# A change to a kernel

A Trainium2 kernel in raw Bass. Each change is traced through the code before it is run; then its result is given, and at the end why.

## The inputs

The reference program's inputs, by name, type and shape:

~~~text
L0_attn_x: float32 [1, 4096, 256]
L0_attn_w_in_local: float32 [768, 256]
L0_attn_b_in_local: float32 [768]
L0_attn_w_out_local: float32 [256, 256]
L0_attn_b_out_local: float32 [256]
L0_attn_w_in_global: float32 [768, 256]
L0_attn_b_in_global: float32 [768]
L0_attn_w_out_global: float32 [256, 256]
L0_attn_b_out_global: float32 [256]
L0_ffn_gate_weight: float32 [32, 256]
L0_ffn_e_score_correction_bias: float32 [32]
L0_ffn_experts_gate_up: float32 [32, 256, 256]
L0_ffn_experts_down: float32 [32, 256, 128]
L0_ffn_shared_gate_w: float32 [256, 256]
L0_ffn_shared_up_w: float32 [256, 256]
L0_ffn_shared_down_w: float32 [256, 256]
~~~

## The kernel

This version passes the check below. Parts that the changes do not touch are left out, as marked.

~~~python
from contextlib import ExitStack
import numpy as np
import concourse.bass as bass
from concourse import mybir
F32 = mybir.dt.float32
I32 = mybir.dt.int32
U32 = mybir.dt.uint32
ALU = mybir.AluOpType
ACT = mybir.ActivationFunctionType
X_AXIS = mybir.AxisListType.X
P = 128
D = 256
KC = D // P
T = 4096
NT = T // P
E = 32
I = 128
# ... lines 18 to 24 left out
SEG = 64
NSEG = T // SEG
HL, HDL = 8, 32
HG, HDG = 4, 64
EPS = 1e-5
ROW = D + 2 * E
COL_W, COL_DEST = D, D + E
CAP = P + T
NOWHERE = 2 * T * TOPK
WHOLE = T * TOPK // P
MIXED = E // 2
# ... lines 36 to 41 stand in the diff
    eng.wait_ge(sem, value)
def by_pairs(eng, n, body):
    body(0, 0)
    body(1, 1)
    with eng.Fori(1, n // 2) as pair:
        body(pair * 2, 0)
        body(pair * 2 + 1, 1)
def visits(i, r, n, per):
    return per * (i // n) if isinstance(i, int) else i * (per // n) - (per // n) * r
def exists(i):
    return not isinstance(i, int) or 0 <= i < NT
def pair_exists(p):
    return not isinstance(p, int) or 0 <= p < NT // 2
def pairs_by_two(eng, body, last):
    body(0, 0)
    body(1, 1)
    with eng.Fori(1, NT // 4 - 1) as g:
        body(g * 2, 0)
        body(g * 2 + 1, 1)
    for p in range(NT // 2 - 2, last):
        body(p, p % 2)
# ... lines 63 to 67 left out
    def did(self, ins):
        ins.then_inc(self.sem, 1)
        self.n += 1
    def sync(self):
        self.eng.wait_ge(self.sem, self.base + self.n)
    def then(self, ins):
        self.did(ins)
        self.sync()
def build(nc, x_in, gate_t, gate_bias, wgu_in, wdn_in, wsg_in, wsu_in, wsd_in,
          wi_l, bi_l, wo_l, bo_l, wi_g, bi_g, wo_g, bo_g, out):
    ctx = ExitStack()
    with ctx:
        def sb(name, shape, dt=F32):
            return ctx.enter_context(nc.sbuf_tensor(name, shape, dt))
        def sem(name):
            return ctx.enter_context(nc.semaphore(name))
        rows_dram = nc.dram_tensor("dispatch_rows", [E * CAP, ROW], F32).ap()
# ... lines 85 to 95 left out
        bil = sb("bil", [P, 3 * KC])
        big = sb("big", [P, 3 * KC])
        bout = sb("bout", [P, 2, D])
        gbias = sb("gbias", [P, E])
        ident = sb("ident", [P, P])
        ones = sb("ones", [P, P])
        before = sb("before", [P, P])
# ... lines 103 to 108 stand in the diff
        iota_blk = sb("iota_blk", [P, 2])
        tok6 = sb("tok6", [P, NT])
        magic = sb("magic", [P, 1])
        padt = sb("padt", [P, ROW])
        xres = sb("xres", [P, NT, D])
        mv = sb("mv", [P, NT, 2])
        rstd = sb("rstd", [P, NT])
# ... lines 116 to 131 left out
        nth = sb("nth", [P, 2, E])
        sel = sb("sel", [P, 3, E])
# ... lines 134 to 144 left out
        blk = sb("blk", [P, 4, ROW])
        rows = blk
# ... lines 147 to 177 left out
        more_rows = flat[:, E * E + 4 * P:E * E + 4 * P + 4 * ROW].rearrange("p (q r) -> p q r", q=4)
# ... lines 179 to 187 left out
        def upper_down(m):
            k = m % DOWNS
            if k >= 10:
                return (xn2, red[:])[k - 10]
# ... lines 192 to 194 left out
        at = [0]
# ... lines 196 to 202 left out
        xn2 = sb("xn2", [P, D])[:]
        kt = sb("kt", [P, 2, 2 * P])[:]
        qt = [t[:].rearrange("p j s -> p (j s)").rearrange("p (m n) -> p m n", m=2) for t in (hsh, ssg)]
        ssub = share(HL, SEG)
        pt = share(HL, SEG)
# ... lines 208 to 216 left out
        seg_qk = yb[:, 0, :].rearrange("p (m s) -> p m s", m=4)
        seg_sub = yb[:, 1:3, :].rearrange("p a (h s) -> p (a h) s", h=HG)
        seg_pt = yb[:, 3, :].rearrange("p (h s) -> p h s", h=HG)
        seg_max = sb("seg_max", [NSEG, HG])
# ... lines 221 to 233 stand in the diff
        sums_of = [(ans[:, 0, 0:4 * D], ans[:, 0, 4 * D:]), (ans[:, 1, 0:4 * D], ans[:, 1, 4 * D:]),
                   (yb[:].rearrange("p k d -> p (k d)"), vv[:].rearrange("p k d -> p (k d)"))]
        bvb = hsh[:].rearrange("p j s -> p (j s)")[:, 0:2 * KC * NSEG].rearrange("p (k s) -> p k s", k=2 * KC)
        ps = ctx.enter_context(nc.psum_tensor("ps", [P, 8, 512], F32))
# ... lines 238 to 247 left out
        pstep = sem("pool_step")
        block = ctx.enter_context(nc.Block())
        taken = sem("pool_taken")
        class RouteSems:
            def __init__(self, n):
# ... lines 253 to 259 left out
                self.sel = s("rt_sel")
# ... lines 261 to 298 left out
        class CombineSems:
            def __init__(self, n):
# ... lines 301 to 310 left out
                self.sum = s("cb_sum")
                self.out = s("cb_out")
        class SumSems:
            def __init__(self):
                s = lambda name: sem(f"{name}_0")
                self.ans = [[s(f"cs_ans{part}_{j}") for j in range(3)] for part in range(2)]
                self.four = s("cs_four")
                self.pair = s("cs_pair")
                self.own = s("cs_own")
                self.sum = s("cs_sum")
        R = [RouteSems(n) for n in range(2)]
        X = [ExpertSems(n) for n in range(2)]
        C0, C1 = SumSems(), CombineSems(1)
        m_w = sem("mean_weights")
        row_b = sem("row_biases")
        row_v = sem("row_vector")
        row_p = sem("row_tensor")
        g_v = sem("glob_vector")
# ... lines 329 to 332 left out
        a_xn = sem("at_xn")
        a_passed = sem("at_passed")
        a_xt = sem("at_xt")
# ... lines 336 to 341 left out
        a_max = sem("at_max")
# ... lines 343 to 368 left out
        def load_dense(sp):
            for dst, src in ((wil, wi_l), (wol, wo_l), (wig, wi_g), (wog, wo_g)):
                sp.dma_start(dst[:], src.rearrange("(c p) d -> p c d", p=P)).then_inc(ld_small, 16)
            with nc.allow_non_contiguous_dma(reason="biases to partitions, once"):
                sp.dma_start(bil[:], bi_l.rearrange("(c p) -> p c", p=P)).then_inc(ld_small, 16)
# ... lines 374 to 377 left out
        def load_experts(sp, p):
# ... lines 379 to 381 left out
            for k in range(2):
                sp.dma_start(rows_dram[bass.ds(p * (2 * CAP) + k * CAP, P), :], padt[:]).then_inc(padded, 16)
# ... lines 384 to 402 left out
        def sp_experts(sp, r, s):
# ... lines 404 to 417 left out
            def load(n, q, m=None):
# ... lines 419 to 422 left out
                sp.dma_start(block_rows(q), rows_dram[bass.ds(at_, P), :]).then_inc(s.ld[q], 16)
            def load_mixed(m):
                n = WHOLE + m
                freed(n)
                for k in range(2):
                    sp.dma_start(block_rows(n % LOADS)[k * SEG:(k + 1) * SEG, :],
                                 rows_dram[bass.ds(row_of(ahead[2 * m + k]), SEG), :]).then_inc(s.ld[n % LOADS], 16)
# ... lines 430 to 432 left out
            def fetch_upper(m):
                sp.reg_load(upper_of(m), itab[0:1, bass.ds(WHOLE + 2 * m + 1, 1)])
            def load_down(m):
# ... lines 436 to 438 left out
                sp.dma_start(upper_down(m), wdn_in[:, bass.ds(e * D, D)]).then_inc(s.downs[m // DOWNS][0], 16)
# ... lines 440 to 459 left out
        def sp_sum(sp, x, s):
# ... lines 461 to 463 left out
            for i in range(NT):
                j = i % 3
                positive(sp, s.four, i - 2)
# ... lines 467 to 479 left out
        def sp_combine(sp, x, s):
# ... lines 481 to 483 left out
            def store(a, b):
                sp.wait_ge(s.sum, b)
# ... lines 486 to 510 left out
        def make_consts(pool):
            st = Steps(pool, pstep)
            st.did(pool.memset(ones[:], 1.0))
            st.did(pool.memset(sel[:, 2, :], 0.0))
            st.did(pool.memset(gmax[:, :, NG:], FILLER))
            st.did(pool.memset(msk[:, :, E:], FILLER))
# ... lines 517 to 522 stand in the diff
            pool.affine_select(out=before[:], in_=ones[:], compare_op=ALU.is_gt, fill=0.0, base=0,
                               pattern=[[1, P]], channel_multiplier=-1).then_inc(consts, 1)
            for g in range(2):
                st.then(pool.memset(share_of[g * SEG:(g + 1) * SEG, g:g + 1], 1.0 / SEG))
            pool.sem_inc(consts, 1)
# ... lines 528 to 532 left out
            iota(iota_thr[:], [[P, E]], SEG, 0)
            iota(iota_blk[:], [[P, 2]], 0, 1)
            iota(tok6[:], [[TOPK * P, NT]], -1, TOPK)
            iota(magic[:], [[0, 1]], MAGIC, 0)
        N_CONST = 9
        def pool_route_fours(pool, s):
            def pair(p, q0):
# ... lines 540 to 542 left out
                for m in range(2 * TOPK):
                    if m == 4 and pair_exists(p + 2) and not (isinstance(p, int) and p == 0):
                        pool.wait_ge(s.xn, p * 2 + 6)
                        pool.sem_inc(s.take, 1)
                    if m == 8 and pair_exists(p + 1):
                        pool.wait_ge(s.sel, p + 2)
                        pool.sem_inc(s.take, 1)
                    q, k = q0 + m // TOPK, m % TOPK
                    pool.indirect_dma_start(
                        out=rows_dram, out_offset=bass.IndirectOffsetOnAxis(ap=idx[:, q, k:k + 1], axis=0),
                        in_=rows[:, q, :], in_offset=None).then_inc(s.scat[q], 16)
            pairs_by_two(pool, lambda p, k: pair(p, 2 * k), NT // 2)
        def pool_route_paced(pool, s):
            def step_of(i, k):
                return ((a_s, i + 1), (a_o, i), (a_qk, i + 3), (a_out, i), (a_v, i + 2), (a_pt, i + 1))[k]
            def pair(p, q0):
# ... lines 559 to 561 left out
                for t in range(2):
                    i = p * 2 + (6 + t)
                    for k in range(TOPK):
                        if exists(i):
                            event, value = step_of(i, k)
                            if not isinstance(value, int) or value <= NT:
# ... lines 568 to 570 left out
                        pool.indirect_dma_start(
                            out=rows_dram, out_offset=bass.IndirectOffsetOnAxis(ap=idx[:, q, k:k + 1], axis=0),
                            in_=rows[:, q, :], in_offset=None).then_inc(s.scat[q], 16)
# ... lines 574 to 578 left out
        def pool_experts(pool, s):
            with pool.Fori(0, NB // ANSWERS) as g:
                for q in range(ANSWERS):
                    pool.wait_ge(s.y, g * ANSWERS + (q + 1))
                    pool.sem_inc(s.take, 1)
                    pool.indirect_dma_start(
                        out=answers_dram, out_offset=bass.IndirectOffsetOnAxis(ap=didx[:, q:q + 1], axis=0),
                        in_=block_answers(q), in_offset=None, bounds_check=T * TOPK - 1,
                        oob_is_err=False).then_inc(s.scat[q], 16)
        def pool_sum(pool, s):
            for i in range(NT):
                two = sums_of[i % 3][1]
                pool.wait_ge(s.ans[1][i % 3], 16 * (i // 3 + 1))
                pool.tensor_tensor(two[:, 0:D], two[:, 0:D], two[:, D:], ALU.add).then_inc(s.pair, 1)
        def pool_combine(pool, s):
            def body(i, j):
                for k, sums in enumerate((two_sums[j][:, 0, :], two_sums[j][:, 1, :], third_sum[j])):
# ... lines 596 to 599 left out
                    pool.tensor_tensor(xtile(i), xtile(i), sums, ALU.add).then_inc(s.part, 1)
            by_pairs(pool, NT, body)
# ... lines 602 to 607 left out
        def mm(out_, lhs, rhs, start=True, stop=True):
            return nc.tensor.matmul(out_, lhs, rhs, start=start, stop=stop)
        def pe_route_t(pe, s, i, q, bank=RT):
# ... lines 611 to 613 left out
            for c in range(KC):
                m = pe.transpose(ps[:, bank, c * P:(c + 1) * P], xn[:, q, c * P:(c + 1) * P], ident[:])
# ... lines 616 to 624 left out
        def pe_route_rk(pe, s, p, bank):
            pe.wait_ge(s.sel, p + 1)
# ... lines 627 to 629 left out
            mm(rk(2, 1), ones[:], sel[:, 1, :], start=False).then_inc(s.rk, 1)
# ... lines 631 to 646 left out
        def pe_route(pe, s):
# ... lines 648 to 658 left out
            def body(p, k):
# ... lines 660 to 697 left out
        def pe_experts(pe, s):
# ... lines 699 to 719 left out
            def mixed_turn(n):
                pe.wait_ge(s.h, n + 1)
                pe.transpose(ps[:, GU + n % 4, D:D + P], hb[:, n % 2, :], ident[:]).then_inc(s.th, 1)
# ... lines 723 to 733 left out
            def step(n, q, m=None):
# ... lines 735 to 750 left out
                elif m is None or n >= 2:
# ... lines 752 to 754 left out
                    mm(ps[:, DN + j, 0:D], hb[:, j, :], wdn[:, bass.ds(e * D, D)]).then_inc(s.d, 1)
# ... lines 756 to 800 left out
        def pe_sum(pe, s):
            def body(i, q):
                j = i % 3
                four = sums_of[j][0]
                pe.wait_ge(s.ans[0][j], 16 * (i // 3 + 1))
                positive(pe, s.sum, i - 3)
                for k in range(4):
                    m = mm(ps[:, q, 0:D], ident[:], four[:, k * D:(k + 1) * D], start=(k == 0), stop=(k == 3))
                m.then_inc(s.four, 1)
            def mean(i):
                pe.wait_ge(m_w, i // 4 + 1)
                for c in range(KC):
                    m = mm(ps[:, MEANS, c * NSEG + 2 * i:c * NSEG + 2 * i + 2], xres[:, i, c * P:(c + 1) * P],
                           share_rstd[:, i, :])
                return m
            for i in range(NT):
                body(i, i % 4)
# ... lines 818 to 832 left out
            def last_means():
                pe.wait_ge(m_w, NT // 4)
                pe.wait_ge(a_xts, 4)
                mm(ps[:, EARLY, 0:NSEG], ones[:], minus_mean[:].rearrange("p n g -> p (n g)")).then_inc(g_p, 1)
# ... lines 837 to 840 left out
        MEANS, EARLY, GL, GS0 = 5, 7, 7, 2
        GAT = 2 * P
        FIRST_K = VO
        def pe_row(pe):
            pe.wait_ge(row_v, 1)
            for c in range(KC):
                mm(ps[0:NSEG, GL, 0:D], bvb[:, c, :], wol[:, c, :], start=(c == 0), stop=False)
                m = mm(ps[0:NSEG, GL, 0:D], bvb[:, KC + c, :], wog[:, c, :], start=False, stop=(c == KC - 1))
            m.then_inc(row_p, 1)
        def pe_seg_qkv(pe):
            xg = lambda c: seg_t[:, c * NSEG:(c + 1) * NSEG]
            pe.wait_ge(g_v, 1)
            for m_ in range(4):
                for c in range(KC):
                    m = mm(ps[:, GL, m_ * NSEG:(m_ + 1) * NSEG], wig[:, c, m_ * P:(m_ + 1) * P], xg(c),
                           start=(c == 0), stop=(c == KC - 1))
            for c in range(KC):
                m = mm(ps[0:NSEG, GL, D:2 * D], xg(c), wig[:, c, 2 * D:3 * D], start=(c == 0), stop=(c == KC - 1))
            m.then_inc(g_p, 1)
        def pe_seg_scores(pe):
            pe.wait_ge(g_v, 3)
            pe.wait_ge(a_ex, 2)
            for h in range(HG):
                r, c = HDG * (h % 2), h // 2
                m = mm(ps[0:NSEG, GS0 + h % 2, GAT + c * NSEG:GAT + (c + 1) * NSEG], seg_qk[r:r + HDG, c, :],
                       seg_qk[r:r + HDG, 2 + c, :])
            m.then_inc(g_p, 1)
        def pe_seg_prob(pe):
            pe.wait_ge(g_a, 1)
            for h in range(HG):
                m = pe.transpose(ps[0:NSEG, GL, h * NSEG:(h + 1) * NSEG], seg_sub[0:NSEG, h, :],
                                 ident[0:NSEG, 0:NSEG])
            m.then_inc(g_p, 1)
        def pe_seg_mix(pe):
            pe.wait_ge(g_v, 5)
            for h in range(HG):
                m = mm(ps[0:NSEG, GL, D + h * HDG:D + (h + 1) * HDG], seg_pt[0:NSEG, h, :],
                       seg_v[0:NSEG, h * HDG:(h + 1) * HDG])
            m.then_inc(g_p, 1)
        def pe_seg_turn(pe):
            pe.wait_ge(g_v, 6)
            for c in range(KC):
                m = pe.transpose(ps[:, GL, c * NSEG:(c + 1) * NSEG], red[0:NSEG, c * P:(c + 1) * P],
                                 ident[0:NSEG, 0:NSEG])
            m.then_inc(g_p, 1)
        def pe_seg_out(pe):
            pe.wait_ge(g_v, 7)
            for c in range(KC):
                m = mm(ps[0:NSEG, GL, D:2 * D], seg_ot[:, c * NSEG:(c + 1) * NSEG], wog[:, c, :],
                       start=(c == 0), stop=(c == KC - 1))
            m.then_inc(g_p, 1)
        def pe_late(pe):
# ... lines 893 to 899 stand in the diff
            positive(pe, a_pts, done)
            for m_ in range(2):
                q = 2 * half + m_
                for c in range(KC):
                    m = mm(ps[:, bank, m_ * 2 * P:(m_ + 1) * 2 * P].rearrange("p (t q) -> p t q", t=2),
# ... lines 905 to 907 left out
        def pe_v(pe, i, n):
            positive(pe, a_vs, i)
            for g in range(2):
                for c in range(KC):
                    for half in range(2):
                        m = mm(ps[half * SEG:(half + 1) * SEG, VO, V0 + g * P:V0 + (g + 1) * P],
                               rows_t(n)[:, c * P + g * SEG:c * P + (g + 1) * SEG],
                               wil[:, c, 2 * D + half * P:2 * D + (half + 1) * P],
                               start=(c == 0), stop=(c == KC - 1))
            m.then_inc(a_v, 1)
        def pe_t2(pe, i, bank=T2, at_=AFTER_S):
            pe.wait_ge(a_xn, i + 1)
            positive(pe, a_ex, i - 3)
            positive(pe, a_xts, i)
            for c in range(KC):
                m = pe.transpose(ps[:, bank, at_ + c * P:at_ + (c + 1) * P], xn2[:, c * P:(c + 1) * P], ident[:])
            m.then_inc(a_xt, 1)
        def pe_out(pe, i):
            pe.wait_ge(a_ots, i + 1)
            positive(pe, a_x2, i)
            first = isinstance(i, int) and i < 2
            for c in range(KC):
                m = mm(ps[:, OUT, D:2 * D], ot[:, c * P:(c + 1) * P], wol[:, c, :],
# ... lines 931 to 934 left out
            else:
                if isinstance(i, int) and i == 2:
                    pe.wait_ge(g_v, 8)
                mm(ps[:, OUT, D:2 * D], selt[:], glob[:], start=False, stop=True).then_inc(a_out, 1)
        def pe_mix(pe, i, j):
# ... lines 940 to 942 left out
            for g in range(2):
                for r in range(4):
                    for half, bank in enumerate((HD, VO)):
                        keys, at_ = slice(half * SEG, (half + 1) * SEG), g * P + r * HDL
                        m = mm(ps[HDL * r:HDL * (r + 1), bank, g * SEG:(g + 1) * SEG],
                               vv[keys, j, at_:at_ + HDL], pt[keys, g * 4 + r, :])
            m.then_inc(a_o, 1)
        def pe_attend(pe, i, j, k, between):
# ... lines 951 to 954 left out
            if isinstance(i, int) and i == 0:
                pe.wait_ge(a_xts, 3)
                pe.wait_ge(C0.sum, NT)
            else:
                pe.wait_ge(a_xts, min(i + 4, NT) if isinstance(i, int) else i + 4)
            if isinstance(i, int) and i == 2:
                pe.wait_ge(g_v, 4)
            for c in range(2):
                for g in range(2):
                    for r in range(4):
                        a, b = HDL * r, SEG * g
                        keys = slice(j * P + b, j * P + b + SEG)
                        m = mm(ps[b:b + SEG, r, c * SEG:(c + 1) * SEG], qt[k][a:a + HDL, c, keys],
                               kt[a:a + HDL, c, keys])
            m.then_inc(a_s, 1)
            turn("after scores")
            if exists(i - 1):
                pe_mix(pe, i - 1, 1 - j)
            if exists(i + 2 - j):
                pe_qk(pe, i + 4 - j, j, i, 1 - k)
            turn("after qk")
            if exists(i - 1):
                pe_out(pe, i - 1)
            turn("after out")
            if exists(i + 1):
                pe_v(pe, i + 1, 2 * k + j + 1)
            turn("after v")
            if exists(i + 4):
# ... lines 983 to 985 left out
            if exists(i + 2 - j):
                pe.wait_ge(a_qks, i + 3)
            pe.sem_inc(a_passed, 1)
            for r in range(4):
                for g in range(2):
                    seg = slice(g * SEG, (g + 1) * SEG)
                    m = pe.transpose(ps[:, QK + g, r * SEG:(r + 1) * SEG],
                                     prob[seg, 2 * r:2 * r + 2, :].rearrange("p h k -> p (h k)"), ident[seg, seg])
            m.then_inc(a_pt, 1)
            turn("last")
        def pe_pass_b(pe, s, last_means):
            def body(p, k):
# ... lines 998 to 1001 left out
                def ranks():
                    if pair_exists(p - 2):
                        pe.wait_ge(a_ex, min(p * 2 + 2, NT) if isinstance(p, int) else p * 2 + 2)
# ... lines 1005 to 1019 left out
                if pair_exists(p):
                    even = {}
                    if isinstance(p, int) and p < 2:
                        even, more = beside[2 * p], beside[2 * p + 1]
# ... lines 1024 to 1036 left out
            beside = [{"after scores": lambda: pe_t2(pe, 3, EARLY, 0), "after qk": last_means,
                       "before prob": lambda: pe.wait_ge(g_v, 1)},
# ... lines 1039 to 1051 left out
        def act_route_ex(act, s, p):
            act.wait_ge(s.lg, p + 1)
            positive(act, s.sel, p)
            act.activation(ex[:], ps[:, RT, LG0:LG0 + 2 * E].rearrange("p (t e) -> p t e", t=2),
                           ACT.Exp, scale=-1.0).then_inc(s.ex, 1)
        def act_route_rows(act, s, p, k):
# ... lines 1058 to 1060 left out
            act.copy(rows[:, 2 * k:2 * k + 2, 0:D], xn[:, 2 * k:2 * k + 2, :]).then_inc(s.rx, 1)
        def act_route(act, s):
# ... lines 1063 to 1072 left out
            def body(p, k):
                if isinstance(p, int) and p == 0:
# ... lines 1075 to 1084 left out
            pairs_by_two(act, body, NT // 2)
        def act_experts(act, s):
# ... lines 1087 to 1092 left out
            def stage(n, j, m):
# ... lines 1094 to 1096 left out
                act.copy(staged[:, j, :, :], wgu[:, :, bass.ds(e * (2 * I), 2 * I)]).then_inc(s.staged, 1)
# ... lines 1098 to 1100 left out
            def step(n, q, m=None):
# ... lines 1102 to 1111 left out
                if m is None or n + 3 < WHOLE:
                    act.reg_load(expert[1 - j], itab[0:1, bass.ds(n + 3, 1)])
                if m is not None and WHOLE <= n + MIXED + 4 < NB:
                    act.reg_load(upper[n + MIXED + 4 - WHOLE], itab[0:1, bass.ds(2 * (n + MIXED + 4) - WHOLE + 1, 1)])
# ... lines 1116 to 1137 left out
        def act_exp_table(act, x):
            act.wait_ge(x.h, NB)
            act.activation(sg[:, 0, 0:1], ones[:, 0:1], ACT.Exp)
        def act_late(act):
            for t in range(2):
                act.copy(late[t][:].rearrange("s (g t) -> s g t", g=2),
                         ident[0:NSEG, 2 * t:2 * t + 2].unsqueeze(2).to_broadcast([NSEG, 2, SEG])
                         ).then_inc(late_s, 1)
        def act_seg_exp(act):
            act.wait_ge(g_v, 4)
            act.activation(seg_sub[0:NSEG, 0:HG, :], seg_sub[0:NSEG, HG:2 * HG, :], ACT.Exp,
                           scale=float(HDG) ** -0.5).then_inc(g_a, 1)
# ... lines 1150 to 1152 left out
            act.copy(vv[:, j, :], ps[:, VO, V0:V0 + D]).then_inc(a_vs, 1)
        def act_qk(act, p, half, k, bank=QK):
            act.wait_ge(a_qk, p * 2 + 1 + half)
            positive(act, a_s, p * 2 - 2 + 2 * half)
            dst = kt if half else qt[k]
# ... lines 1158 to 1176 stand in the diff
            act.copy(pt.rearrange("p (g r) q -> p g (r q)", g=2), ps[:, QK:QK + 2, 0:4 * SEG]).then_inc(a_pts, 1)
        def act_attend(act, i, p, j, k, between):
            def turn(place):
                if place in between:
                    between[place]()
            if exists(i - 1):
                act_prob(act, i - 1)
# ... lines 1184 to 1195 stand in the diff
            if pair_exists(p + 1):
                act_qk(act, p + 1, j, 1 - k)
            if exists(i + 1):
                act_v(act, i + 1, 1 - j)
            turn("after v")
            if exists(i + 4):
                act_xt(act, i + 4, 2 * k + j)
            turn("last")
        def act_pass_b(act, s):
            def body(p, k):
                even, odd = {}, {}
                if isinstance(p, int) and p == 1:
                    even["first"] = lambda: act_seg_exp(act)
                if pair_exists(p - 2):
                    even["first"] = lambda: act_route_ex(act, s, p - 2)
                if pair_exists(p - 1):
                    odd["after v"] = lambda: act_route_xt(act, s, p * 2 - 2, 2 * (1 - k))
# ... lines 1213 to 1218 left out
                if pair_exists(p):
                    act_attend(act, p * 2, p, 0, k, even)
# ... lines 1221 to 1225 left out
                        act_heads(act, NT - 1)
                        for t in range(2):
                            act_route_xt(act, s, p * 2 - 2 + t, 2 * (1 - k) + t)
                    act_route_rows(act, s, p - 2, k)
# ... lines 1230 to 1235 stand in the diff
            act_v(act, 0, 0)
            act_xt(act, 2, 2)
            act_xt(act, 3, 3, EARLY, 0)
            pairs_by_two(act, body, NT // 2 + 2)
        def inverse_root(st, var, y, a, b, steps=3):
# ... lines 1241 to 1243 left out
            st.then(v.tensor_scalar(y.bitcast(I32), b.bitcast(I32), -1.0, float(MAGIC), ALU.mult, ALU.add))
# ... lines 1245 to 1253 left out
        def xtile(i):
            return xres[:, bass.ds(i, 1), :].rearrange("p a d -> p (a d)")
        def mean_of(i):
            return mv[:, bass.ds(i, 1), 0:1].rearrange("p a b -> p (a b)")
        def v_statistics(v, st, i, n, steps=3, at=0):
            st.sync()
            v.sem_inc(vpassed, 1)
            for t in range(n):
                st.did(v.bn_stats(stats4[:, at + t, :], xtile(i + t)))
# ... lines 1263 to 1269 left out
        def v_norm(v, s, p, k, at):
            positive(v, s.xt, p * 2 - 2)
            positive(v, s.rx, p - 1)
            for t in range(2):
                v.tensor_scalar(xn[:, 2 * k + t, :], xtile(p * 2 + t), mv4[:, at + t, 0:1],
                                rstd4[:, at + t:at + t + 1], ALU.subtract, ALU.mult).then_inc(s.xn, 1)
        def v_route_groups(v, st, s, p):
# ... lines 1277 to 1284 left out
            st.then(v.tensor_tensor(sfc[:], sc[:], gbias[:].unsqueeze(1).to_broadcast([P, 2, E]), ALU.add))
            st.did(v.tensor_reduce(gmax[:, :, 0:NG], sfc[:].rearrange("p t (g e) -> p t g e", g=NG), X_AXIS, ALU.max))
# ... lines 1287 to 1292 left out
            for t in range(2):
                st.did(v.scalar_tensor_tensor(
                    out=msk[:, t, 0:E].rearrange("p (g e) -> p g e", g=NG),
                    in0=grep[:, t, 0:NG].unsqueeze(2).to_broadcast([P, NG, GS]), scalar=CHOSEN,
                    in1=sfc[:, t, :].rearrange("p (g e) -> p g e", g=NG), op0=ALU.is_equal, op1=ALU.mult))
        def v_route_six(v, st, s, p):
# ... lines 1299 to 1309 left out
            v.tensor_scalar(sel[:, 0:2, :], mrep[:, :, 0:E], CHOSEN, None, ALU.is_equal).then_inc(s.sel, 1)
        def v_route_ranks(v, st, s, p, bank):
            v.wait_ge(s.rk, p + 1)
            st.then(v.tensor_tensor(slot[:], ps[:, bank, RK0:RK0 + 2 * E].rearrange("p (t e) -> p t e", t=2),
                                    base[:].unsqueeze(1).to_broadcast([P, 2, E]), ALU.add))
            v.tensor_tensor(base[:], ps[:, bank, RK0 + 2 * E:RK0 + 3 * E], base[:], ALU.add).then_inc(s.rkr, 1)
        def v_route_weights(v, st, s, p, k):
# ... lines 1317 to 1331 stand in the diff
            st.did(v.scalar_tensor_tensor(out=rows[:, two, COL_W:COL_W + E], in0=cw[:], scalar=SCALE * HALF,
                                          in1=csum[:, 2, :].unsqueeze(2).to_broadcast([P, 2, E]),
                                          op0=ALU.mult, op1=ALU.mult))
        def v_route_slots(v, st, s, p, k):
            v.wait_ge(s.rkr, p + 1)
            st.then(v.tensor_tensor(slotm[:], sel[:, 0:2, :], slot[:], ALU.mult))
# ... lines 1338 to 1341 left out
        def v_pairs(v, st, body, last, steps, rest=2):
            body(0, 0)
            body(1, 1)
            start = st.base + st.n
            groups = (NT // 2 - rest) // 2
            with v.Fori(1, groups) as g:
                st.rebase(g * steps + (start - steps))
                for k in range(2):
                    body(g * 2 + k, k)
                assert st.n == steps, (st.n, steps)
# ... lines 1352 to 1358 stand in the diff
                if pair_exists(p):
                    v_statistics(v, st, p * 2, 4)
            def hidden(p):
                for t in range(2):
# ... lines 1363 to 1366 left out
            def add_shared(p):
                for t in range(2):
                    v.wait_ge(s.sh_d, p * 2 + t + 1)
                    v.scalar_tensor_tensor(out=xtile(p * 2 + t), in0=ps[:, SHARED_DN + t, 0:D], scalar=HALF,
                                           in1=xtile(p * 2 + t), op0=ALU.mult, op1=ALU.add).then_inc(s.sh_x, 1)
            def body(p, k):
                if isinstance(p, int) and p == 0:
# ... lines 1374 to 1390 left out
                if isinstance(p, int) and p == 1:
# ... lines 1392 to 1411 left out
            v_pairs(v, st, body, NT // 2, 2 * ROUTE_STEPS + 20)
        def halves_of_partitions(v, st):
            odd, upper, nth_ = (tcol[:, k:k + 1] for k in range(3))
            st.did(v.tensor_reduce(odd, ident[:, SEG:].rearrange("p (m k) -> p k m", k=2)[:, 1, :], X_AXIS, ALU.add))
            st.did(v.tensor_reduce(upper, ident[:, SEG:], X_AXIS, ALU.add))
            st.then(v.tensor_scalar(nth_, iota_blk[:, 0:1], -float(SEG), None, ALU.add))
            st.did(v.tensor_scalar(half_of[:, 2:3], odd, float(SEG), None, ALU.mult))
            st.then(v.tensor_scalar(half_of[:, 0:1], upper, float(CAP), -float(CAP), ALU.mult, ALU.add))
# ... lines 1420 to 1423 left out
        def v_table(v, st, r, s):
# ... lines 1425 to 1429 left out
            st.then(v.tensor_tensor(cmp_[:], cnt.unsqueeze(2).to_broadcast([P, E, E]),
                                    iota_thr[:].unsqueeze(1).to_broadcast([P, E, E]), ALU.is_gt))
            st.then(v.tensor_reduce(nb, cmp_[:], X_AXIS, ALU.add))
            st.did(v.tensor_tensor_scan(cum, ones[:, 0:E], nb, 0.0, ALU.mult, ALU.add))
            st.then(v.scalar_tensor_tensor(out=lent[:], in0=nb, scalar=-float(P), in1=cnt, op0=ALU.mult, op1=ALU.add))
            st.then(v.tensor_scalar(lent[:], lent[:], 0.0, None, ALU.is_gt))
            st.then(v.tensor_tensor_scan(over, ones[:, 0:E], lent[:], 0.0, ALU.mult, ALU.add))
            mixed, left, at_, whole, off = (tcol[:, 8 + k:9 + k] for k in range(5))
            st.then(v.tensor_scalar(left, cum[:, E - 1:E], -float(WHOLE), 0.0, ALU.add, ALU.max))
# ... lines 1439 to 1446 left out
            for h in range(2):
# ... lines 1448 to 1452 left out
                st.did(v.tensor_reduce(ecol, ge, X_AXIS, ALU.add))
# ... lines 1454 to 1467 left out
                if h:
                    st.then(v.scalar_tensor_tensor(out=lcol, in0=mixed, scalar=float(SEG), in1=lcol,
# ... lines 1470 to 1474 left out
                st.then(v.tensor_scalar(fcol, fcol, float(P), 0.0, ALU.add, ALU.max))
# ... lines 1476 to 1478 left out
                st.then(v.tensor_scalar(ecol, ecol, float(E - 1), None, ALU.min))
                st.did(v.tensor_scalar(diag[:, h, :], ident[:], ecol, None, ALU.mult))
                st.did(v.tensor_scalar(diag[:, 2 + h, :], ident[:], fcol, None, ALU.mult))
                st.then(v.tensor_scalar(diag_twice[:, h, :], ident[:], tcol_, None, ALU.mult))
# ... lines 1483 to 1485 left out
            st.did(v.tensor_scalar(skip[:, 0:WHOLE], ps[:, 1, 0:WHOLE], iota_blk[:, 0:1], float(NOWHERE),
                                   ALU.is_gt, ALU.mult))
            for k in range(2):
                rows_ = slice(k * SEG, (k + 1) * SEG)
                of_half = lambda bank: ps[rows_, bank, WHOLE:NB + MIXED].rearrange("p (m k) -> p m k", k=2)[:, :, k]
                st.did(v.tensor_copy(etab[rows_, WHOLE:NB], of_half(0)))
                st.did(v.tensor_scalar(skip[rows_, WHOLE:NB], of_half(1), iota_blk[rows_, 0:1], float(NOWHERE),
# ... lines 1493 to 1495 left out
        def v_experts(v, st, s):
            start = st.base + st.n
            st.rebase(start)
            def pick(n, q):
# ... lines 1500 to 1503 left out
                for k, (col, out_) in enumerate(((COL_W, wcol), (COL_DEST, dcol))):
                    v.scalar_tensor_tensor(
                        out=picked[:, k, :], in0=iota_e[:], scalar=etab[:, bass.ds(n, 1)],
                        in1=block_rows(b)[:, col:col + E], op0=ALU.is_equal, op1=ALU.mult,
                        accum_out=out_[:, q:q + 1]).then_inc(s.pick, 1)
            def step(n, q, m=None):
# ... lines 1510 to 1514 left out
                if m is None or n >= 2:
                    at_, k = (q + 6) % 8, (q + 6) % 8 % ANSWERS
                    per = 16 // ANSWERS
                    positive(v, s.scat[k],
                             16 * ((n - 2) // ANSWERS) if isinstance(n, int) else n * per - (2 + k) * per)
                    st.did(v.tensor_tensor(didx[:, k:k + 1], dcol[:, at_:at_ + 1], skip[:, bass.ds(n - 2, 1)], ALU.add))
# ... lines 1521 to 1537 left out
        def v_sum(v, st, s):
            def own(i):
                v.wait_ge(s.pair, i + 1)
                v.tensor_tensor(xtile(i), sums_of[i % 3][1][:, 0:D], xtile(i), ALU.add).then_inc(s.own, 1)
            def stats_of(i):
                v.wait_ge(s.sum, i + 1)
                st.sync()
                v.sem_inc(vpassed, 1)
                st.did(v.bn_stats(stats[:], xtile(i)))
# ... lines 1547 to 1550 left out
            def roots(g, turn):
                a, b = newt[:, 0, 0:4], newt[:, 1, 0:4]
                if turn == 0:
                    st.sync()
                    st.did(v.tensor_copy(mv[:, bass.ds(g * 4, 4), :], mv4[:]))
                    seed(st, mv4[:, :, 1], rstd4[:], a, b)
                else:
                    newton(st, rstd4[:], a, b, 1)
# ... lines 1559 to 1564 stand in the diff
                        v.scalar_tensor_tensor(out=minus_mean[:, four, :], in0=share_rstd[:, four, :], scalar=-1.0,
                                               in1=mv[:, four, 0:1].to_broadcast([P, 4, 2]),
                                               op0=ALU.mult, op1=ALU.mult).then_inc(m_w, 1)
            def final(i, q):
                v.wait_ge(s.own, i + 1)
                v.wait_ge(s.four, i + 1)
                v.tensor_tensor(xtile(i), ps[:, q, 0:D], xtile(i), ALU.add).then_inc(s.sum, 1)
            def body(g, q):
                i = g * 4 + q
                done, turn = (g - 1, q - 1) if q else (g - 2, 3)
                if exists(i):
                    if exists(i - 2):
                        stats_of(i - 2)
                    own(i)
                    if i in (12, 14):
                        v_xn2(v, (i - 12) // 2)
                    if exists(i - 2):
                        finish_stats((q + 2) % 4)
                    if exists(i - 1):
                        final(i - 1, (q + 3) % 4)
                elif i == NT:
                    v_xn2(v, 2)
# ... lines 1587 to 1590 left out
                if i == NT:
                    final(NT - 1, 3)
                    v_xn2(v, 3)
                    stats_of(NT - 1)
                    finish_stats(3)
            v.wait_ge(ld_small, N_SMALL)
            for k, b in enumerate((bil, big)):
# ... lines 1598 to 1608 stand in the diff
            body(NT // 4, 0)
            def last_roots():
                for turn in range(4):
                    roots(NT // 4 - 1, turn)
            return last_roots
        def v_combine(v, st, s):
# ... lines 1615 to 1619 left out
            def final(i):
                v.wait_ge(s.part, i * 3 + 3)
                v.wait_ge(s.d, i + 1)
                v.scalar_tensor_tensor(out=xtile(i), in0=ps[:, 4 + i % 4, 0:D], scalar=HALF, in1=xtile(i),
                                       op0=ALU.mult, op1=ALU.add).then_inc(s.sum, 1)
# ... lines 1625 to 1641 left out
        def v_seg_means(v, st):
# ... lines 1643 to 1645 left out
            v.tensor_tensor(seg_t.rearrange("p (c s) -> p c s", c=KC),
                            ps[:, MEANS, 0:KC * NSEG].rearrange("p (c s) -> p c s", c=KC),
                            seg_v[:, 0:NSEG].unsqueeze(1).to_broadcast([P, KC, NSEG]), ALU.add).then_inc(g_v, 1)
        def v_seg_qkv(v):
            v.wait_ge(g_p, 3)
            v.tensor_tensor(seg_qk, ps[:, GL, 0:4 * NSEG].rearrange("p (m t) -> p m t", m=4),
                            big[:, 0:4].unsqueeze(2).to_broadcast([P, 4, NSEG]), ALU.add).then_inc(g_v, 1)
            v.tensor_copy(seg_v[0:NSEG, :], ps[0:NSEG, GL, D:2 * D]).then_inc(g_v, 1)
        def v_seg_scores(v, st):
            v.wait_ge(g_p, 4)
            sview = ps[0:NSEG, GS0:GS0 + 2, GAT:GAT + 2 * NSEG].rearrange("p r (c k) -> p r c k", c=2)
            mview = seg_max[:].rearrange("p (c r) -> p r c", c=2)
            st.then(v.tensor_reduce(mview, sview, X_AXIS, ALU.max))
            v.tensor_tensor(seg_sub[0:NSEG, HG:2 * HG, :].rearrange("p (c r) k -> p r c k", c=2), sview,
                            mview.unsqueeze(3).to_broadcast([NSEG, 2, 2, NSEG]), ALU.subtract).then_inc(g_v, 1)
        def v_seg_prob(v, st):
            v.wait_ge(g_p, 5)
            v.tensor_copy(seg_pt[0:NSEG, :, :],
                          ps[0:NSEG, GL, 0:HG * NSEG].rearrange("p (h q) -> p h q", h=HG)).then_inc(g_v, 1)
            st.then(v.tensor_reduce(seg_den[:], seg_sub[0:NSEG, 0:HG, :], X_AXIS, ALU.add))
            st.then(v.reciprocal(seg_rden[:], seg_den[:]))
        def v_seg_mix(v):
            v.wait_ge(g_p, 6)
            v.tensor_tensor(red[0:NSEG, :].rearrange("p (h d) -> p h d", h=HG),
                            ps[0:NSEG, GL, D:2 * D].rearrange("p (h d) -> p h d", h=HG),
                            seg_rden[:].unsqueeze(2).to_broadcast([NSEG, HG, HDG]), ALU.mult).then_inc(g_v, 1)
        def v_seg_turn(v):
            v.wait_ge(g_p, 7)
# ... lines 1674 to 1680 stand in the diff
            for t in range(2):
                st.did(v.tensor_tensor(xtile(t), ps[:, GL, t * D:(t + 1) * D], xtile(t), ALU.add))
        def v_xn2(v, i):
            positive(v, a_xt, i)
            v.tensor_scalar(xn2, xtile(i), mean_of(i), rstd[:, bass.ds(i, 1)],
                            ALU.subtract, ALU.mult).then_inc(a_xn, 1)
        def v_out(v, i):
            v.wait_ge(a_out, i + 1)
            v.tensor_tensor(xtile(i), ps[:, OUT, D:2 * D], xtile(i), ALU.add).then_inc(a_x2, 1)
        def v_attend(v, st, i, between):
            def turn(place):
                if place in between:
# ... lines 1693 to 1701 stand in the diff
            turn("after out")
            v.wait_ge(a_ex, i + 1)
            positive(v, a_pt, i)
            st.then(v.reciprocal(rden[:], psum_[:]))
# ... lines 1706 to 1713 stand in the diff
                even, odd = {}, {}
                def statistics():
                    v.wait_ge(a_x2, p * 2)
                    v_statistics(v, st, p * 2 - 2, 2, 1)
# ... lines 1718 to 1721 left out
                if pair_exists(p - 1):
                    even["last"] = statistics
                if pair_exists(p - 2):
                    even["after max"] = lambda: v_route_groups(v, st, s, p - 2)
                    odd["after prob"] = lambda: v_route_ranks(v, st, s, p - 2, RK_ATTEND)
# ... lines 1727 to 1730 left out
                def middle():
                    if pair_exists(p - 1):
                        normed()
                    if pair_exists(p - 2):
# ... lines 1735 to 1744 stand in the diff
                if isinstance(p, int) and p == 1:
                    def out_and_late():
                        v_seg_out(v)
                        v_late(v, st)
                        statistics()
                    even["after max"] = lambda: v_seg_prob(v, st)
                    even["after out"] = lambda: v_seg_mix(v)
                    even["after prob"] = lambda: v_seg_turn(v)
                    even["last"] = out_and_late
                if pair_exists(p):
                    v_attend(v, st, p * 2, even)
                    v_attend(v, st, p * 2 + 1, odd)
                else:
# ... lines 1758 to 1760 left out
                        v_out(v, NT - 1)
                        statistics()
                        normed()
                    v_route_ranks(v, st, s, p - 2, RK_ATTEND)
# ... lines 1765 to 1771 stand in the diff
            load_inputs(sp)
            def more(p):
                if isinstance(p, int):
                    load_dense(sp)
# ... lines 1776 to 1778 left out
            sp_sum(sp, X[0], C0)
# ... lines 1780 to 1784 left out
        def _(pool):
# ... lines 1786 to 1788 left out
            pool_sum(pool, C0)
# ... lines 1790 to 1793 left out
        def _(pe):
# ... lines 1795 to 1801 left out
            last_means = pe_sum(pe, C0)
# ... lines 1803 to 1807 left out
        def _(act):
            act.wait_ge(consts, N_CONST)
            act.activation(sg[:, 0, 0:1], ones[:, 0:1], ACT.Exp)
# ... lines 1811 to 1818 left out
        def _(v):
# ... lines 1820 to 1824 left out
            last_roots = v_sum(v, st, C0)
            v_pass_b(v, st, R[1], last_roots)
# ... lines 1827 to 1860 left out
~~~

## The check

Each version is built for the chip and then run in the instruction-level simulator with its race detector on. The run must end, and the outputs must be finite and agree with the reference within bounds. A version can fail by a data race, a semaphore race, a deadlock, NaN or inf, wrong values, a read of memory that it has not written, or a refusal by the build. The simulator fills memory that was never written with NaN and refuses most reads of bytes that still belong to an earlier tile.

## Change 1, to the kernel above

~~~diff
--- before.py
+++ after.py
@@ -36,6 +36,7 @@
 NB = WHOLE + MIXED
 MAGIC = 0x5F3759DF
 FILLER, CHOSEN = -3.0e38, 3.0e38
+QSCALE = -float(HDL) ** -0.5
 def positive(eng, sem, value):
     if isinstance(value, int) and value <= 0:
         return
@@ -103,6 +104,8 @@
         share_of = sb("share_of", [P, 2])
         share_rstd = sb("share_rstd", [P, NT, 2])
         minus_mean = sb("minus_mean", [P, NT, 2])
+        shift = sb("shift", [P, NT])
+        again = sb("again", [P, 2, E])
         iota_e = sb("iota_e", [P, E])
         iota_cap = sb("iota_cap", [P, E])
         iota_thr = sb("iota_thr", [P, E])
@@ -221,13 +224,12 @@
         seg_den = sb("seg_den", [NSEG, HG])
         seg_rden = sb("seg_rden", [NSEG, HG])
         vv = sb("vv", [P, 2, D])
-        smax = sb("smax", [P, HL])
         nmax = sb("nmax", [P, HL])
         psum_ = sb("psum_", [P, HL])
         prob = sb("prob", [P, HL, SEG])
         rden = sb("rden", [P, HL])
-        selt = sb("selt", [NSEG, P])
-        glob = sb("glob", [NSEG, D])
+        selt = sb("selt", [P, P])
+        glob = sb("glob", [P, D])
         late = [sb(f"late{t}", [NSEG, P]) for t in range(2)]
         pair_ssg = [t[:].rearrange("p j s -> p (j s)") for t in (ssg, xbt)]
         pair_hsh = [t[:].rearrange("p j s -> p (j s)") for t in (hsh, vv)]
@@ -517,6 +519,10 @@
             st.did(pool.memset(padt[:, 0:COL_DEST], 0.0))
             st.did(pool.memset(padt[:, COL_DEST:ROW], float(NOWHERE)))
             st.did(pool.memset(share_of[:], 0.0))
+            st.did(pool.memset(glob[:], 0.0))
+            st.did(pool.memset(again[:], 1.0))
+            st.sync()
+            st.did(pool.memset(again[:, 1, 0:1], 0.0))
             st.sync()
             pool.affine_select(out=ident[:], in_=ones[:], compare_op=ALU.is_equal, fill=0.0, base=0,
                                pattern=[[-1, P]], channel_multiplier=1).then_inc(consts, 1)
@@ -893,7 +899,7 @@
             pe.wait_ge(g_v, 8)
             pe.wait_ge(late_s, 2)
             for t in range(2):
-                m = mm(ps[:, GL, t * D:(t + 1) * D], late[t][:], glob[:])
+                m = mm(ps[:, GL, t * D:(t + 1) * D], late[t][:], glob[0:NSEG, :])
             m.then_inc(late_p, 1)
         def pe_qk(pe, n, half, done, k, bank=QK):
             pe.wait_ge(a_xts, n)
@@ -1158,19 +1164,26 @@
             for m_ in range(2):
                 b = 2 * half + m_
                 a = act.activation(dst[:, m_, :], ps[:, bank, m_ * 2 * P:(m_ + 1) * 2 * P], ACT.Identity,
-                                   bias=bil[:, b:b + 1])
+                                   bias=bil[:, b:b + 1], scale=1.0 if half else QSCALE)
             a.then_inc(a_qks, 1)
         def act_heads(act, i):
             act.wait_ge(a_o, i + 1)
             positive(act, a_out, i)
             act.copy(ot.rearrange("p (c q) -> p c q", c=KC), ps[:, HD:VO + 1, 0:P]).then_inc(a_ots, 1)
             act.copy(selt[:].rearrange("s (g t) -> s g t", g=2),
-                     ident[0:NSEG, bass.ds(i * 2, 2)].unsqueeze(2).to_broadcast([NSEG, 2, SEG])
+                     ident[:, bass.ds(i * 2, 2)].unsqueeze(2).to_broadcast([P, 2, SEG])
                      ).then_inc(a_sel, 1)
         def act_xt(act, i, n, bank=T2, at_=AFTER_S):
             act.wait_ge(a_xt, i + 1)
             positive(act, a_v, i - 3)
             act.copy(rows_t(n), ps[:, bank, at_:at_ + D]).then_inc(a_xts, 1)
+        def act_xn2(act, i):
+            act.wait_ge(a_xt, i)
+            if isinstance(i, int) and i in (4, 5):
+                act.wait_ge(C0.sum, i + 1 if i == 4 else NT)
+                act.wait_ge(m_w, 2 if i == 4 else NT // 4)
+            act.activation(xn2, xtile(i), ACT.Identity, bias=shift[:, bass.ds(i, 1)], scale=rstd[:, bass.ds(i, 1)]
+                           ).then_inc(a_xn, 1)
         def act_prob(act, i):
             act.wait_ge(a_pt, i + 1)
             positive(act, a_o, i)
@@ -1184,12 +1197,14 @@
             turn("first")
             if exists(i - 1):
                 act_heads(act, i - 1)
+            if exists(i + 4):
+                act_xn2(act, i + 4)
             act.wait_ge(a_max, i + 1)
             for h in range(HL):
                 r, c = h % 4, h // 4
                 at_ = 2 * r + c
                 a = act.activation(ssub[:, at_, :], ps[:, r, c * SEG:(c + 1) * SEG], ACT.Exp,
-                                   bias=nmax[:, h:h + 1], scale=float(HDL) ** -0.5,
+                                   bias=nmax[:, h:h + 1], scale=-1.0,
                                    accum_out=psum_[:, at_:at_ + 1])
             a.then_inc(a_ex, 1)
             turn("after exp")
@@ -1230,6 +1245,7 @@
             act_late(act)
             act_xt(act, 0, 0, EARLY, 0)
             act_xt(act, 1, 1, EARLY, D)
+            act.wait_ge(row_v, 1)
             act_qk(act, 0, 0, 0)
             act_qk(act, 0, 1, 0, FIRST_K)
             act.wait_ge(C0.own, NT - 2)
@@ -1317,15 +1333,14 @@
             two = slice(2 * k, 2 * k + 2)
             v.wait_ge(s.sel, p + 1)
             st.did(v.tensor_tensor(cw[:], sc[:], sel[:, 0:2, :], ALU.mult))
-            for t in range(2):
-                st.did(v.tensor_tensor_scan(nth[:, t, :], ones[:, 0:E], sel[:, t, :], 0.0, ALU.mult, ALU.add))
+            st.did(v.tensor_tensor_scan(nth[:].rearrange("p t e -> p (t e)"), again[:].rearrange("p t e -> p (t e)"),
+                                        sel[:, 0:2, :].rearrange("p t e -> p (t e)"), 0.0, ALU.mult, ALU.add))
             st.sync()
             for q in (2 * k, 2 * k + 1):
                 positive(v, s.scat[q], visits(p, k, 2, 16 * TOPK))
             st.did(v.tensor_reduce(csum[:, 0, :], cw[:], X_AXIS, ALU.add))
-            for t in range(2):
-                st.did(v.tensor_scalar(rows[:, 2 * k + t, COL_DEST:ROW], nth[:, t, :],
-                                       tok6[:, bass.ds(p * 2 + t, 1)], None, ALU.add))
+            st.did(v.tensor_tensor(rows[:, two, COL_DEST:ROW], nth[:],
+                                   tok6[:, bass.ds(p * 2, 2)].unsqueeze(2).to_broadcast([P, 2, E]), ALU.add))
             st.sync()
             st.then(v.tensor_scalar(csum[:, 1, :], csum[:, 0, :], 1e-20, None, ALU.add))
             st.then(v.reciprocal(csum[:, 2, :], csum[:, 1, :]))
@@ -1352,7 +1367,7 @@
             st.rebase(start + (groups - 1) * steps)
             for p in range(2 * groups, last):
                 body(p, p % 2)
-        ROUTE_STEPS = 27
+        ROUTE_STEPS = 25
         def v_route(v, st, s):
             st.then(v.tensor_copy(base[:], iota_cap[:]))
             def statistics(p):
@@ -1559,6 +1574,9 @@
                     if turn == 3:
                         four = slice(g * 4, g * 4 + 4)
                         st.did(v.tensor_copy(rstd[:, four], rstd4[:]))
+                        st.sync()
+                        st.did(v.scalar_tensor_tensor(out=shift[:, four], in0=rstd[:, four], scalar=-1.0,
+                                                      in1=mv[:, four, 0], op0=ALU.mult, op1=ALU.mult))
                         st.then(v.tensor_tensor(share_rstd[:, four, :],
                                                 share_of[:].unsqueeze(1).to_broadcast([P, 4, 2]),
                                                 rstd4[:].unsqueeze(2).to_broadcast([P, 4, 2]), ALU.mult))
@@ -1598,11 +1616,12 @@
                 for c in range(KC):
                     v.tensor_copy(bvb[:, k * KC + c, :],
                                   b[:, 2 * KC + c:2 * KC + c + 1].to_broadcast([P, NSEG])).then_inc(row_b, 1)
-            v.wait_ge(row_b, 2 * KC)
+            v.tensor_scalar(bil[:, 0:2], bil[:, 0:2], QSCALE, None, ALU.mult).then_inc(row_b, 1)
+            v.wait_ge(row_b, 2 * KC + 1)
             v.sem_inc(row_v, 1)
             v.wait_ge(row_p, 1)
-            st.then(v.tensor_tensor(glob[:], ps[0:NSEG, GL, 0:D], bout[0:NSEG, 0, :], ALU.add))
-            st.did(v.tensor_tensor(glob[:], glob[:], bout[0:NSEG, 1, :], ALU.add))
+            st.then(v.tensor_tensor(glob[0:NSEG, :], ps[0:NSEG, GL, 0:D], bout[0:NSEG, 0, :], ALU.add))
+            st.did(v.tensor_tensor(glob[0:NSEG, :], glob[0:NSEG, :], bout[0:NSEG, 1, :], ALU.add))
             for g in range(NT // 4):
                 for q in range(4):
                     body(g, q)
@@ -1674,7 +1693,7 @@
             v.tensor_copy(seg_ot, ps[:, GL, 0:KC * NSEG]).then_inc(g_v, 1)
         def v_seg_out(v):
             v.wait_ge(g_p, 8)
-            v.tensor_tensor(glob[:], ps[0:NSEG, GL, D:2 * D], glob[:], ALU.add).then_inc(g_v, 1)
+            v.tensor_tensor(glob[0:NSEG, :], ps[0:NSEG, GL, D:2 * D], glob[0:NSEG, :], ALU.add).then_inc(g_v, 1)
         def v_late(v, st):
             v.wait_ge(late_p, 1)
             v.wait_ge(a_x2, 2)
@@ -1693,9 +1712,8 @@
                     between[place]()
             v.wait_ge(a_s, i + 1)
             sview = ps[:, 0:4, 0:2 * SEG].rearrange("p r (c k) -> p r c k", c=2)
-            mview = smax[:].rearrange("p (c r) -> p r c", c=2)
-            st.then(v.tensor_reduce(mview, sview, X_AXIS, ALU.max))
-            v.tensor_scalar(nmax[:], smax[:], -float(HDL) ** -0.5, None, ALU.mult).then_inc(a_max, 1)
+            mview = nmax[:].rearrange("p (c r) -> p r c", c=2)
+            v.tensor_reduce(mview, sview, X_AXIS, ALU.min).then_inc(a_max, 1)
             turn("after max")
             if exists(i - 1):
                 v_out(v, i - 1)
@@ -1706,8 +1724,6 @@
             v.tensor_tensor(prob[:], ssub, rden[:].unsqueeze(2).to_broadcast([P, HL, SEG]),
                             ALU.mult).then_inc(a_pr, 1)
             turn("after prob")
-            if exists(i + 5):
-                v_xn2(v, i + 5)
             turn("last")
         def v_pass_b(v, st, s, last_roots):
             def body(p, k):
@@ -1735,10 +1751,7 @@
                         v_route_six(v, st, s, p - 2)
                 odd["after max"] = middle
                 if isinstance(p, int) and p == 0:
-                    def roots_and_rows():
-                        last_roots()
-                        v_xn2(v, 4)
-                    even["after max"] = roots_and_rows
+                    even["after max"] = last_roots
                     even["after out"] = lambda: v_seg_means(v, st)
                     odd["after max"] = lambda: v_seg_qkv(v)
                     odd["after prob"] = lambda: v_seg_scores(v, st)
@@ -1765,7 +1778,7 @@
                     v_route_weights(v, st, s, p - 2, k)
                     v_route_slots(v, st, s, p - 2, k)
             st.then(v.tensor_copy(base[:], iota_cap[:]))
-            v_pairs(v, st, body, NT // 2 + 2, 2 * (ROUTE_STEPS + 16 + 4), rest=4)
+            v_pairs(v, st, body, NT // 2 + 2, 2 * (ROUTE_STEPS + 16 + 2), rest=4)
         out_tiles = out.rearrange("b (n p) d -> p (b n) d", p=P)
         @block.sync
         def _(sp):
~~~

### Trace

1. Hunks in order.
 - QSCALE = -(32)^-0.5 is added.
 - `shift` [P,32] and `again` [P,2,32] are added. `smax` goes. `selt` and `glob` grow from 64 to 128 partitions.
 - Pool memsets `glob` and `again`.
 - `pe_late` reads `glob[0:NSEG]`.
 - `act_qk` scales q by QSCALE. `act_heads` writes all of `selt`.
 - `act_xn2` is new on ScalarE. It waits on a_xt, C0.sum and m_w, and increments a_xn. It is called in `act_attend`.
 - The exp scale becomes -1.0. ACT waits on row_v.
 - `v_route_weights` uses one scan and one add. ROUTE_STEPS goes 27 to 25.
 - `roots` writes `shift`.
 - `bil[:, 0:2]` is scaled in place and the row_b wait is 5.
 - `v_attend` reduces by min straight into `nmax`. `v_xn2` leaves pass B, and the pass B step constant falls from +4 to +2.

2. Space: shift adds 128 bytes and again 256, while smax gives back 32, so growth is 352 bytes before padding. The partition growth of `selt` and `glob` costs no bytes per partition. The total cannot be formed from the printed lines.

3. Who writes rows 64..127 of `selt` and `glob` before `mm(ps[:, OUT, D:2 * D], selt[:], glob[:]...)`? The pool memsets all of `glob`, then syncs before the affine_selects that increment consts. VectorE writes only rows 0..63 later. `selt` rows 64..127 come from `ident[:, 2i:2i+2]`, with i at most 31, so columns are at most 63 and those rows are zero. Zero times zero adds nothing. The consts waits of VectorE and PE are in omitted lines; ACT's printed one is N_CONST, and the pool adds no consts increment, so 9 still holds.

4. Does the single scan restart at token tile 1? `again` is 1.0 everywhere, a sync follows, then `again[:, 1, 0:1]` is 0.0, with another sync. State = again*state + sel. At flat index 32 the state becomes 0 + sel[1,0]. That equals the second old scan. The add takes [P,2,32] `nth` and tok6 columns 2p, 2p+1 broadcast; the target is rows slots 2k, 2k+1, 32 columns wide. The shapes match. The `st.sync()` between scan and add remains.

5. Step counts. Weights: two scans become one and two adds become one, so 27-2=25, in both v_route and pass B. Attend: the removed `st.then` of the max leaves only the reciprocal, so one step instead of two. With two attends per pair, 4 becomes 2 in `2 * (ROUTE_STEPS + 16 + 2)`. `v_xn2` never counted. The extra `shift` step lies in `roots`, run from Python-unrolled v_sum and from body(0,0), before `start = st.base + st.n` is taken. The assertion holds.

6. Sign of the scores. qt = QSCALE*psum + bil, where bil[:,0:2] was already multiplied by QSCALE, so qt = -(q+b)/sqrt(32). PSUM holds -s. The min is -max s, stored in `nmax`. Exp(-1*(-s) + nmax) = exp(s - max). `kt` keeps scale 1.0 and bias columns 2,3; the v bias uses columns 4,5. `mview` keeps the (c r) order, so `nmax[:, h]` still matches h = 4c + r.

7. Can ACT read `bil` before or during its scaling? The scaling increments row_b; 4 copies plus 1 make 5, VectorE waits 5, then increments row_v. ACT waits row_v >= 1 before `act_qk(act, 0, 0, 0)`. That increment sits at the head of v_sum behind ld_small only, so ACT cannot block it.

8. `nmax` reuse. VectorE writes nmax for i+1 after waiting a_ex >= i+1 in attend i, hence after all eight exps of i. The a_max increment is on the reduce itself, so ACT reads a finished value and the PSUM banks 0..3 are not read by both at once.

9. `act_xn2` operands. `shift` = -rstd*mean, so rstd*x + shift is the old (x-mean)*rstd. `rstd` is copied, then `st.sync()`, then `shift`, then `st.then` of share_rstd, which waits for shift as well, then minus_mean with m_w. Hence m_w >= 2 proves shift for tiles 4..7. The Trainium skill, page on ScalarE activation LUTs, gives func(scale*in + bias) with [128,1] pointers for both.

10. First trips. Attend 0 on ACT: xn2(4) waits a_xt >= 4, C0.sum >= 5, m_w >= 2. `act_xt(act, 3, 3, EARLY, 0)` already waited a_xt >= 4 before the loop. Attend 1: xn2(5) waits C0.sum 32 and m_w 8. VectorE reaches 8 in attend 0 after max, through `last_roots`, with only a_s >= 1 before it. No cycle arises: `last_roots` is VectorE work alone. Later tiles rely on ACT having passed these waits in order.

11. Middle trip, i=10. ACT xn2(14) waits a_xt >= 14; `act_xt` of tile 13 in attend 9 had waited for that. PE's t2(14) wants a_xn 15, which ACT raises before exp(10), and a_ex 11, raised right after. The last Fori trip has i=27, tile 31; i=28 and above are Python integers and `exists` stops them. No deadlock here.

12. Two engines increment a_xn: is a wait ambiguous? VectorE gives 1..4, ACT gives 5 onward. ACT's fifth follows a_xt >= 4, and PE raised that after waiting a_xn >= 4. The order is forced. The same chain orders VectorE's write of `xn2` for tile 3, PE's transposes, and ACT's overwrite.

13. Does ACT's read of xtile(i+4) meet a VectorE write? C0.sum covers the last write of v_sum. `v_out` of that tile waits a_out for it, after PE consumed xn2(i+4). `v_late` touches tiles 0 and 1 only.

14. Did the removed sync after max cover pending steps? The VectorE page of the Trainium skill warns that DRAIN does not make same-engine read-after-write safe. Candidate: statistics at even "last", then `normed` at odd "after max". The final branch runs `statistics()` and `normed()` adjacently, with no attend between, so the ordering lies inside them. `last_roots` turn 0 starts with `st.sync()`. `v_seg_prob` and `v_seg_scores` use `st.then`. `v_late` is followed by statistics, which syncs first. `v_route_groups` has its head in omitted lines; nothing printed shows it reading the pending output of slots.

15. Forecast: no printed line yields a fault. The riskiest new access is ACT's write of `xn2` with the moved producer role; `act.wait_ge(a_xt, i)` closes it, and m_w plus C0.sum close its inputs. Residual doubt rests on the removed sync and on the unseen space total. The version should pass.

Verdict before the run: it passes the check (chance of passing: 85 in 100).

### Result

The version passed the check. It also gave the right result on a Trainium2 chip.

## Why change 1 passed

A near version failed with a data race:

~~~text
RaceCondition: Serialization hazard (Pool instruction with Q7 core 4 writing SBUF partitions 64-79 then Pool instruction with Q7 core 0 writing SBUF partitions 64-79): the earlier instruction is Pool instruction #11 and engine Pool is only synchronized with Pool instructions through #4 when the current instruction issues; two Q7 cores both reading, or both writing, the same 16 SBUF partitions at the same time can corrupt data and hang the Pool engine (seen on trn2 hardware). Make the Pool engine wait for the earlier instruction's completion before it issues the current one.
Earlier instruction:
[cut]
~~~

From that version to this one:

~~~diff
--- before.py
+++ after.py
@@ -520,5 +520,5 @@
             st.did(pool.memset(padt[:, COL_DEST:ROW], float(NOWHERE)))
             st.did(pool.memset(share_of[:], 0.0))
-            st.did(pool.memset(glob[NSEG:, :], 0.0))
+            st.did(pool.memset(glob[:], 0.0))
             st.did(pool.memset(again[:], 1.0))
             st.sync()
~~~

The place most easily broken is the pool's clearing of the rows of `glob` that VectorE never writes. `st.did(pool.memset(share_of[:], 0.0))`, a full-height memset, runs just before `st.did(pool.memset(glob[:], 0.0))` with no sync between. Both start at partition 0, so Q7 core 4 serves partitions 64-79 in each, and no second core touches them.

The near version wrote `glob[NSEG:, :]`, which starts at partition 64. Its core 0 then serves 64-79, while core 4 may still be writing those partitions for Pool instruction #11, likely the `share_of` memset. The message says Pool was synchronized only through #4. Two different tensors do not help: the message's rule is about two cores on the same 16 partitions. The core count from the operand's start is a settled fact. The later `share_of[g * SEG:(g + 1) * SEG, ...]` memset with g = 1 also starts at 64, but the `st.then` of g = 0 waits before it.

The wider memset also supplies finite zeros in rows 64 to 127 for `mm(ps[:, OUT, D:2 * D], selt[:], glob[:], ...)`. `st.sync()` follows before the `affine_select` calls. The moved `xn2` writer is held by `act.wait_ge(a_xt, i)`, and its inputs by the `m_w` and `C0.sum` waits.

The trace in hindsight. The forecast was right, and steps 6 and 9 to 13 closed the arithmetic and the handover of `xn2`. The risk shown by the near version was not weighed: step 3 examined the `glob` memset for values and for `consts`, never for which Q7 core serves partitions 64-79 next to the unsynced `share_of` memset. Step 14 rested on left-out lines, the head of `v_route_groups` and the body of `normed`; step 2 left the space total open and step 3 left the VectorE and PE waits on `consts` unseen. The passing build settles the space, and the clean simulator run found no race from the removed sync or those waits.

To carry over. When a Pool memset is added beside unsynced Pool writes, compare the start partitions: a start at 64 after a start at 0 that reaches past partition 63 puts two Q7 cores on the same 16 partitions, even in different tensors, unless Pool waits for the earlier one.
